# A change to a kernel

A Trainium2 kernel in raw Bass. Each change is traced through the code before it is run; then its result is given, and at the end why.

## The inputs

From the reference program:

~~~python
kernel_name = 'mk_xattn_ffn_d2_seqx_r4_f63f3b'
~~~

The reference program's inputs, by name, type and shape:

~~~text
x: float32 [32, 128, 256]
ctx_1024: float32 [32, 128, 256]
L0_xattn_Wq: float32 [256, 256]
L0_xattn_bq: float32 [256]
L0_xattn_Wk: float32 [256, 256]
L0_xattn_bk: float32 [256]
L0_xattn_Wv: float32 [256, 256]
L0_xattn_bv: float32 [256]
L0_xattn_Wo: float32 [256, 256]
L0_xattn_bo: float32 [256]
L0_ffn_w_freq_real: float32 [256, 256]
L0_ffn_w_freq_imag: float32 [256, 256]
L0_ffn_bias: float32 [256]
L1_xattn_w_qk: float32 [256, 512]
L1_xattn_b_qk: float32 [512]
L1_xattn_w_value: float32 [256, 256]
L1_xattn_b_value: float32 [256]
L1_xattn_w_off: float32 [256, 128]
L1_xattn_b_off: float32 [128]
L1_xattn_w_attw: float32 [256, 64]
L1_xattn_b_attw: float32 [64]
L1_xattn_w_out: float32 [256, 256]
L1_xattn_b_out: float32 [256]
L1_ffn_w_gate: float32 [768, 256]
L1_ffn_w_up: float32 [768, 256]
L1_ffn_w_down: float32 [256, 768]
~~~

## The kernel

This version passes the check below. Parts that the changes do not touch are left out, as marked.

~~~python
from contextlib import ExitStack
import numpy as np
import concourse.bass as bass
from concourse import mybir
# ... lines 5 to 10 stand in the diff
AX = mybir.AxisListType
B, L, D = 32, 128, 256
H, DH = 16, 16
DC = D // 128
NP = 4
TOPK = 4
I = 768
IC = I // 128
WBLK = 32
QUAD = 4
NQ = B // QUAD
# ... lines 22 to 25 left out
SLOTS = 4
TURN = 16
PAIRS = NQ * TURN
RING = 8
SUMS = PAIRS // 2
# ... lines 31 to 36 stand in the diff
DEQ = 2 * 3 * I * D // 128 // B
def constants():
    t = np.arange(L)
    f = np.arange(L // 2)
    w = 2 * np.pi * np.outer(t, f) / L
# ... lines 42 to 90 left out
def staggered(engine, n, steps):
    lag = max(k for k, _ in steps)
    head = lag + 2 + (lag % 2)
    turns = max(0, (n - head) // 2)
    def tick(t, parity, peeled):
        for k, step in steps:
            if not peeled or 0 <= t - k < n:
                step(t - k, (parity - k) % 2)
    for t in range(head):
        tick(t, t % 2, True)
    if turns:
        with engine.Fori(0, turns) as i:
            for u in range(2):
                tick(i * 2 + (head + u), u, False)
    for t in range(head + 2 * turns, n + lag):
        tick(t, t % 2, True)
def late(b, k):
    return not isinstance(b, int) or b >= k
def by_group(engine, tick):
    last = B // GRP
# ... lines 111 to 113 left out
    with engine.Fori(2, last) as g:
# ... lines 115 to 119 left out
def by_quad(engine, step):
    for t in range(2):
        step(t, t)
    with engine.Fori(1, NQ // 2 - 1) as i:
# ... lines 124 to 127 left out
def before_last(t):
    return not isinstance(t, int) or t < NQ - 1
def lagging(g, j, lag):
    b = g * GRP + (j - lag)
    return b if not isinstance(b, int) or 0 <= b < B else None
def is_group(g):
    return not isinstance(g, int) or 0 <= g < B // GRP
def at(b, n=1):
    return bass.ds(b, n) if not isinstance(b, int) else slice(b, b + n)
def build(nc, x, ctx_in, wq, wk, wv, wo, bq, bk, bv, bo, wfr, wfi, bf, wval, bval, woff, boff,
          watt, batt, wout, bout, wgate, wup, wdown, c_big, c_four, c_small, c_sel, c_mask, c_col, out):
# ... lines 139 to 144 stand in the diff
        def sb(name, shape, dt=F32, scope=ctx):
            return scope.enter_context(nc.sbuf_tensor(name, shape, dt))
        pair = [ctx.enter_context(nc.psum_tensor(f"pair{i}", [128, 2, 512], F32)) for i in range(4)]
        bank = [pair[i // 2][:, i % 2, :] for i in range(8)]
        big = sb("big", [128, 7, 128])
# ... lines 150 to 154 left out
        half = sb("half", [128, B])
        sampling = ExitStack()
        down_a = sb("down_a", [128, 2, QUAD * L], F32, sampling)
        sampling.close()
        xn = sb("xn", [128, 2, D])
# ... lines 160 to 179 stand in the diff
        small_f = sb("small_f", [3, 2, 128])
        small = sb("small", [3, 2, 128], BF16)
        dc3, ones3 = small[:, 0, :], small[:, 1, :]
        idn16 = sb("idn16", [128, 128], BF16)
        mask = sb("mask", [QUAD * H, D + QUAD])
# ... lines 185 to 187 left out
        after0 = ExitStack()
        parts_place = ExitStack()
        parts = sb("parts", [128, GRP * H, STRIPE], BF16, parts_place)
        parts_place.close()
        vz = sb("vz", [128, 2, QUAD, D], F32, after0)
        attT = sb("attT", [128, DC, QUAD * L], F32, after0)
        after0.close()
# ... lines 195 to 199 left out
        lay0 = ExitStack()
        c_sb = sb("c_sb", [128, B, D], F32, lay0)
        split = ExitStack()
# ... lines 203 to 205 left out
        split.close()
        vhat = sb("vhat", [128, B, D], F32, lay0)
        cst = sb("cst", [128, 2, D], F32, lay0)
        fold_place = ExitStack()
        pqT = sb("pqT", [128, 2, DC, D], F32, fold_place)
        fold_place.close()
# ... lines 212 to 217 left out
        setup = ExitStack()
        wnat = sb("wnat", [128, 4, DC, D], F32, setup)
        onat = sb("onat", [128, DC, 2 * HP], F32, setup)
        setup.close()
# ... lines 222 to 230 left out
        four_place = ExitStack()
# ... lines 232 to 236 left out
        lay0.close()
        lay1 = ExitStack()
        ctx_place = ExitStack()
        rows = sb("rows", [128, NQ, SLOTS, QUAD * L], BF16, ctx_place)
        ctx_place.close()
# ... lines 242 to 247 left out
        weigh = ExitStack()
# ... lines 249 to 256 left out
        weigh.close()
        sample = ExitStack()
# ... lines 259 to 263 left out
        sample.close()
        lay1.close()
# ... lines 266 to 284 left out
            sem("xn2_ready"), sem("tr2_done"), sem("tr2_copied"), sem("mm2_done"), sem("x2_done"))
        stored = sem("stored")
        load_g, deq_step, gw_turned, gw_kept = sem("load_g"), sem("deq_step"), sem("gw_turned"), sem("gw_kept")
        xn4_done, ends_done, xq_ready, xq_turned, xq_kept = (
# ... lines 289 to 298 stand in the diff
        v63_mm, v63_kept = sem("v63_mm"), sem("v63_kept")
        wstep, logit_ready, exp_done = sem("wstep"), sem("logit_ready"), sem("exp_done")
        ccx_ready, w63_ready = sem("ccx_ready"), sem("w63_ready")
        load_sel, sel_ready = sem("load_sel"), sem("sel_ready")
# ... lines 303 to 308 left out
        attT_copied, out_mm, x3_done, vz_clear, vz_ready = (
            sem("attT_copied"), sem("out_mm"), sem("x3_done"), sem("vz_clear"), sem("vz_ready"))
        parts_clear, summed = sem("parts_clear"), sem("summed")
        def at_seq(b):
# ... lines 313 to 320 stand in the diff
        turned_parts = parts[:].rearrange("p (b n h) s -> p b n (h s)", b=GRP, n=SLOTS)
        def tile_of(n, i):
            q, c, flip, pp, a = n // 16, n // 8 % 2, n // 4 % 2, n // 2 % 2, n % 2
            r = a ^ flip
# ... lines 325 to 327 left out
        def keep_rows(engine, g, u):
            engine.wait_ge(parts_turned, g * 2 + u + 1)
            for n in range(SLOTS):
                out_rows = rows[:, at(g * 2 + u), n, :].rearrange("p o t -> p (o t)")
                if u == 0:
                    nc.scalar.activation(out_rows, bank[4 + n], ACT.Copy).then_inc(rows_kept[0], 1)
# ... lines 334 to 338 left out
        def _(sp):
            for i in range(8):
                sp.dma_start(x_sb[:, i * XL:(i + 1) * XL, :], xr[:, i * XL:(i + 1) * XL, :]).then_inc(load_x[i], 16)
            for i in range(8):
                sp.dma_start(c_sb[:, i * XL:(i + 1) * XL, :], cr[:, i * XL:(i + 1) * XL, :]).then_inc(load_ctx[i], 16)
            sp.wait_ge(bias_split, 4)
# ... lines 345 to 350 stand in the diff
                sp.dma_start(outr[:, i * 2:(i + 1) * 2, :], x_sb[:, i * 2:(i + 1) * 2, :]).then_inc(stored, 16)
            sp.wait_ge(stored, 16 * (B // 2))
        @block.gpsimd
        def _(pool):
# ... lines 355 to 361 left out
            def stage_ctx(b, s):
                if late(b, 2):
                    pool.wait_ge(ft_done, b - 1)
                nc.gpsimd.tensor_copy(cst[:, s, :], c_sb[:, at(b), :]).then_inc(ctx_staged, 1)
            def stage_pairs(first, last):
                for i in range(-(-first * 2 // XL), last * 2 // XL):
                    pool.wait_ge(load_ctx[i], 16)
                with pool.Fori(first, last) as k:
# ... lines 370 to 381 left out
            def product_b(b, s):
                if late(b, 2):
                    pool.wait_ge(inv_done, b - 1)
                nc.gpsimd.tensor_tensor(
                    ab[:, s, 1, :].rearrange("p (h d) -> p h d", h=H),
                    vhat[:, at(b), :].rearrange("p o (h d) -> p (o h) d", h=H),
                    what[:, 1, at(b * H, H)].unsqueeze(2).broadcast_to([128, H, DH]),
                    ALU.mult).then_inc(pb_done, 1)
            pool.wait_ge(what_done, 2)
            staggered(pool, B, [(0, product_b)])
            rstd_pow(2)
            rstd_pow(3)
            def stage_ctx1(b, s):
                if late(b, 2):
                    pool.wait_ge(tr3_done, b - 1)
                nc.gpsimd.tensor_copy(cst1[:, s, :], c_sb[:, at(b), :]).then_inc(ctx1_staged, 1)
            def tick_pool(g, j):
# ... lines 399 to 401 left out
                if j == 1 and is_group(g - 2):
                    pool.wait_ge(mid_done, g - 1)
                    nc.gpsimd.tensor_tensor(part_rows(2), ccx_rows, part_rows(1), ALU.subtract).then_inc(lo_done, 1)
# ... lines 405 to 413 left out
            def part_heads(q, c):
                if q:
                    pool.wait_ge(taken, (q - 1) * 8 + c * 4 + 4)
                for r in range(2):
                    def heads(a):
                        return a[:, :, c * 128:(c + 1) * 128].rearrange("p b (m r d) -> p b m r d", r=2, d=DH)[:, :, :, r, :]
                    nc.gpsimd.tensor_copy(heads(vz[:, r]), heads(v_sb[:, at(q * QUAD, QUAD), :])).then_inc(vz_ready, 1)
            def edge(q):
                if q:
                    pool.wait_ge(edge_used, 2 * q)
                nc.gpsimd.tensor_tensor(v63m[:], v63[:, at(q), :].rearrange("p o d -> p (o d)"), mask[:, 0:D], ALU.mult).then_inc(edge_ready, 1)
                nc.gpsimd.tensor_tensor(w63m[:], w63T[:, at(q), :].broadcast_to([QUAD * H, QUAD, L]),
                                        mask[:, D:].unsqueeze(2).broadcast_to([QUAD * H, QUAD, L]), ALU.mult).then_inc(edge_ready, 1)
# ... lines 427 to 444 left out
            def widen(t, s, before=0):
                if before or late(t, 2):
                    pool.wait_ge(hid_mm, (before + t - 1) * IC)
                if not before:
                    pool.wait_ge(xq_kept, (t + 1) * QUAD)
                nc.gpsimd.tensor_copy(xqs[:, s], xqT[:, :, at_tokens(t)]).then_inc(xqs_ready, 1)
            for t in range(2):
                widen(t, t)
# ... lines 453 to 466 stand in the diff
            act.dma_start(small_f[:], c_small).then_inc(load_c, 16)
            for i, w in enumerate((wq, wk, wv, wo)):
                act.dma_start(wnat[:, i], w.rearrange("(c p) d -> p c d", p=128)).then_inc(load_w, 16)
            for name, src in (("bq", bq), ("bk", bk), ("bv", bv), ("bo", bo), ("bf", bf), ("bval", bval), ("bout", bout)):
# ... lines 471 to 487 left out
            for i in range(4):
                act.wait_ge(wt_done, i + 1)
                nc.scalar.activation(wT[:, i], bank[i][:].rearrange("p (c o) -> p c o", c=DC), ACT.Copy).then_inc(wt_copied, 1)
            def copy_ft(b, s):
                act.wait_ge(ft_done, b + 1)
                if late(b, 2):
                    act.wait_ge(proj_done, b - 1)
                nc.scalar.activation(ft_sb[:, s].rearrange("p c t -> p (c t)"), bank[s][:], ACT.Copy).then_inc(ft_copied, 1)
            def copy_qv(b, s):
                act.wait_ge(proj_done, b + 1)
                if late(b, 2):
                    act.wait_ge(prod_done, b - 1)
                nc.scalar.activation(q_sb[:, s, :], bank[2 + s][:, 0:D], ACT.Copy).then_inc(q_copied, 1)
                nc.scalar.activation(vhat[:, at(b), :].rearrange("p o d -> p (o d)"), bank[4 + s][:, 0:D], ACT.Copy).then_inc(v_copied, 1)
            staggered(act, B, [(0, copy_ft), (1, copy_qv)])
            for i in range(2):
                act.wait_ge(fold_mm, i + 1)
                nc.scalar.activation(pqT[:, i], bank[4 + i][:].rearrange("p (c o) -> p c o", c=DC), ACT.Copy).then_inc(fold_copied, 1)
# ... lines 506 to 508 left out
            nc.scalar.activation(fold[:], bank[6][:].rearrange("p (c o) -> p c o", c=DC), ACT.Copy).then_inc(fold_copied, 1)
            for i in range(9):
                act.wait_ge(gw_turned, i + 1)
                nc.scalar.activation((wgT, wuT, wdT)[i // 3][:].rearrange("p c o -> p (c o)")[:, (i % 3) * 512:(i % 3 + 1) * 512],
                                     bank[6 + i % 2][:], ACT.Copy).then_inc(gw_kept, 1)
            act.wait_ge(wtr_done, 1)
            nc.scalar.activation(wcol[:], bank[1][:], ACT.Copy).then_inc(wcol_done, 1)
            for i in range(2):
                act.wait_ge(what_mm, i + 1)
                nc.scalar.activation(what[:, i, :], bank[2 + i][:], ACT.Copy).then_inc(what_done, 1)
            def copy_oT(b, s):
# ... lines 520 to 522 left out
                nc.scalar.activation(oT[:, s].rearrange("p c t -> p (c t)"), bank[4 + s][:, 0:D], ACT.Copy).then_inc(oT_copied, 1)
            staggered(act, B, [(0, copy_oT)])
            def copy_tr2(b, s):
# ... lines 526 to 528 left out
                nc.scalar.activation(tr_sb[:, s].rearrange("p c t -> p (c t)"), bank[s][:, 0:D], ACT.Copy).then_inc(tr2_copied, 1)
            staggered(act, B, [(0, copy_tr2)])
            def copy_tr3(b, s):
# ... lines 532 to 534 left out
                nc.scalar.activation(tr_sb[:, s].rearrange("p c t -> p (c t)"), bank[s][:, 0:D], ACT.Copy).then_inc(tr3_copied, 1)
                cT = bank[s][:, D:].rearrange("p (c t) -> p c t", c=DC)
                nc.scalar.activation(cdup[:, s].rearrange("p c (g j) -> p c g j", g=2),
                                     cT[:, :, JH:].unsqueeze(2).broadcast_to([128, DC, 2, JH]), ACT.Copy).then_inc(tr3_copied, 1)
                nc.scalar.activation(ctx63[:, :, at(b * H, H)], cT[:, :, JH - 1:JH].broadcast_to([128, DC, H]), ACT.Copy).then_inc(tr3_copied, 1)
            def keep_v(b, s):
                act.wait_ge(mm3_done, b + 1)
                nc.scalar.activation(v_sb[:, at(b), :].rearrange("p o d -> p (o d)"), bank[2 + s][:, 0:D], ACT.Copy).then_inc(v_kept, 1)
            act.wait_ge(load_sel, 16)
            nc.scalar.activation(sel[:], sel_f[:], ACT.Copy).then_inc(sel_ready, 1)
            act.wait_ge(sel_ready, 1)
            def tick_act(g, j):
# ... lines 547 to 552 left out
                if is_group(g - 1):
# ... lines 554 to 556 left out
                    if j == 6:
# ... lines 558 to 560 left out
                        nc.scalar.activation(part_rows(0), ccx_rows, ACT.Copy).then_inc(hi_done, 1)
                if is_group(g - 2):
                    if j == 0:
                        act.wait_ge(res_done, g - 1)
                        nc.scalar.activation(part_rows(1), ccx_rows, ACT.Copy).then_inc(mid_done, 1)
                    if j == 3:
                        keep_rows(act, g - 2, 0)
                if isinstance(g, int) and g == B // GRP and j == 4:
                    for q in range(NQ):
                        act.wait_ge(v63_mm, q + 1)
                        nc.scalar.activation(v63[:, q, :], bank[q % 2][0:QUAD * H, 0:D], ACT.Copy).then_inc(v63_kept, 1)
            by_group(act, tick_act)
            act.wait_ge(w63_turned, 1)
            for u in range(2):
                nc.scalar.activation(w63T[:].rearrange("p (g u) t -> p g u t", u=2)[:, :, u, :],
                                     bank[0][u * QUAD * H:(u + 1) * QUAD * H, :].rearrange("p (g t) -> p g t", t=L), ACT.Copy).then_inc(w63_kept, 1)
# ... lines 577 to 586 left out
            def keep_attT(q, c):
# ... lines 588 to 590 left out
                nc.scalar.activation(attT[:, c, :], bank[4 + c][:], ACT.Copy).then_inc(attT_copied, 1)
# ... lines 592 to 594 left out
            def keep_xq(b, s):
                act.wait_ge(xq_turned, b + 1)
                nc.scalar.activation(xqT[:, :, at_seq(b)], bank[s][:, 0:D].rearrange("p (c t) -> p c t", c=DC),
                                     ACT.Copy, bias=-MAGIC).then_inc(xq_kept, 1)
            def keep_gate(t):
                for oc in range(IC):
                    act.wait_ge(hid_mm, t * IC + oc + 1)
                    nc.scalar.activation(wide[:, oc, at_tokens(t)], bank[2 + oc][:], ACT.Copy).then_inc(hid_kept, 1)
            def keep_quad(t, u):
                if before_last(t):
                    for k in range(QUAD):
                        keep_xq((t + 1) * QUAD + k, k % 2)
                keep_gate(t)
# ... lines 608 to 644 stand in the diff
                nc.scalar.activation(hid[:, 2 + s], wide[:, :, at_seq(b)], ACT.Identity, scale=unit[:, 4, 3:4], bias=unit[:, 7, 0:1]).then_inc(o_round, 1)
            act.wait_ge(unit_step, 1 + 5 * 5)
            staggered(act, B, [(0, round_o)])
        @block.tensor
        def _(pe):
            mm = nc.tensor.matmul
            pe.wait_ge(load_c, 32)
            pe.wait_ge(load_w, 16 * 4)
            for i in range(4):
                for oc in range(DC):
                    for dc in range(DC):
                        last = nc.tensor.transpose(bank[i][:, dc * D + oc * 128:dc * D + oc * 128 + 128],
                                                   wnat[:, i, oc, dc * 128:(dc + 1) * 128], IDN)
# ... lines 658 to 661 left out
            def transform(b, s):
                pe.wait_ge(xn_ready, b + 1)
                pe.wait_ge(ctx_staged, b + 1)
                if late(b, 2):
                    pe.wait_ge(ft_copied, b - 1)
                for c in range(DC):
                    mm(bank[s][:, c * 128:(c + 1) * 128], xn[:, s, c * 128:(c + 1) * 128], FWD, start=True, stop=True)
                for c in range(DC):
                    last = mm(bank[s][:, D + c * 128:D + (c + 1) * 128], cst[:, s, c * 128:(c + 1) * 128], FWD,
                              start=True, stop=True)
                last.then_inc(ft_done, 1)
            def project(b, s):
                pe.wait_ge(ft_copied, b + 1)
                if late(b, 2):
                    pe.wait_ge(prod_done, b - 1)
                    pe.wait_ge(v_copied, b - 1)
                mm(bank[2 + s][:], dc3, bias3[:, BAT["bq"]:BAT["bq"] + 2 * D], start=True, stop=False)
                for i in range(2):
                    for c in range(DC):
                        mm(bank[2 + s][:, i * D:(i + 1) * D], ft_sb[:, s, i * DC + c, :], wT[:, i, c, :],
                           start=False, stop=(i == 1 and c == DC - 1))
                mm(bank[4 + s][:, 0:D], dc3, bias3[:, BAT["bv"]:BAT["bv"] + D], start=True, stop=False)
                for c in range(DC):
                    last = mm(bank[4 + s][:, 0:D], ft_sb[:, s, DC + c, :], wT[:, 2, c, :], start=False, stop=(c == DC - 1))
                last.then_inc(proj_done, 1)
            staggered(pe, B, [(0, transform), (1, project)])
            pe.wait_ge(sab_done, B)
            for k in range(4):
                mm(bank[0][:, k * L:(k + 1) * L], sab[:, 0, k * 128:(k + 1) * 128], MA, start=True, stop=False)
                last = mm(bank[0][:, k * L:(k + 1) * L], sab[:, 1, k * 128:(k + 1) * 128], MB, start=False, stop=True)
# ... lines 692 to 714 left out
            for i in range(9):
                if i >= 2:
                    pe.wait_ge(gw_kept, i - 1)
                for k in range(4):
                    w, c, oc, width = blocks[i * 4 + k]
# ... lines 720 to 727 left out
            for i, m in enumerate((FWD, SWP)):
                mm(bank[2 + i][:], m, wcol[:], start=True, stop=True).then_inc(what_mm, 1)
# ... lines 730 to 833 left out
            def down_sides(n):
                for i in range(2):
# ... lines 836 to 838 left out
                    mm(bank[6 + i], sel[g:g + 32, pp, 1, :], rows[g:g + 32, q, c * 2 + a, :], start=True, stop=True).then_inc(down_mm, 1)
            def take(k):
# ... lines 841 to 843 left out
                for tile in ([n] if k < SUMS - 2 else [n - 2, n]):
# ... lines 845 to 848 left out
                    for b in range(QUAD):
                        for i in range(2):
                            q, c, r, pp, a, m, g = tile_of(tile, i)
                            h = c * 128 + 32 * m
                            last = mm(bank[4 + c][32 * m:32 * m + 32, b * 128:(b + 1) * 128], vz[:, r, b, h:h + 32],
# ... lines 854 to 856 left out
            def project_att(q, i):
# ... lines 858 to 860 left out
                mm(bank[5][:].rearrange("p (b d) -> p b d", b=2), ones3,
                   bias3[:, BAT["bout"]:BAT["bout"] + D].unsqueeze(1).broadcast_to([3, 2, D]), start=True, stop=False)
                for b in range(2):
                    for c in range(DC):
                        last = mm(bank[5][:, b * D:(b + 1) * D], attT[:, c, (2 * i + b) * L:(2 * i + b + 1) * L], wout_sb[:, c, :],
                                  start=False, stop=(b == 1 and c == DC - 1))
                last.then_inc(out_mm, 1)
            def clear_att(q, c):
# ... lines 869 to 874 left out
                mm(bank[4 + c], v63m[:, c * 128:(c + 1) * 128], w63m[:].rearrange("p b t -> p (b t)"),
# ... lines 876 to 897 left out
            def spread_peak(n):
                pe.wait_ge(peak_col, n + 1)
                nc.tensor.transpose(bank[0][:, 0:128], unit[:, n, 0:1].broadcast_to([128, 128]), IDN).then_inc(peak_spread, 1)
            spread_peak(0)
            def turn_xq(b, s):
                pe.wait_ge(xq_ready, b + 1)
                if late(b, 2):
                    pe.wait_ge(xq_kept, b - 1)
# ... lines 906 to 941 stand in the diff
                    pe.wait_ge(y_done, b - 1)
# ... lines 943 to 949 stand in the diff
        def _(dve):
            V = nc.vector
            def moments(b):
                V.bn_stats(stats[:, at(b), :].rearrange("p o s -> p (o s)"), x_sb[:, at(b), :].rearrange("p o d -> p (o d)")).then_inc(bn_done, 1)
            def split_biases():
# ... lines 955 to 958 left out
                V.tensor_tensor(bres[:], brow[:], split3[0], ALU.subtract).then_inc(bias_split, 1)
# ... lines 960 to 962 left out
                V.tensor_tensor(split3[2], bres[:], split3[1], ALU.subtract).then_inc(bias_split, 1)
            def ln_variance(n, part):
# ... lines 965 to 970 left out
                V.tensor_tensor(r1, me, mo, ALU.subtract).then_inc(ln_step, 1)
                V.tensor_tensor(r2, ve, vo, ALU.add).then_inc(ln_step, 1)
                dve.wait_ge(ln_step, k + 2)
                V.scalar_tensor_tensor(r3, r1, 0.25, r1, ALU.mult, ALU.mult).then_inc(ln_step, 1)
                dve.wait_ge(ln_step, k + 4)
                V.scalar_tensor_tensor(r2, r2, 1.0 / D, r3, ALU.mult, ALU.add).then_inc(ln_step, 1)
                dve.wait_ge(ln_step, k + 5)
                V.tensor_scalar(r4, r2, LN_EPS, None, ALU.add).then_inc(ln_step, 1)
            def ln_finish(n):
# ... lines 980 to 983 left out
                V.scalar_tensor_tensor(nmr[:], lnt[:, 0, :], -0.5, rstd[:], ALU.mult, ALU.mult).then_inc(ln_ready, 1)
                dve.wait_ge(ln_ready, n)
            def normalise(b, s, ready):
                V.tensor_scalar(xn[:, s, :], x_sb[:, at(b), :].rearrange("p o d -> p (o d)"), rstd[:, at(b)], nmr[:, at(b)],
                                ALU.mult, ALU.add).then_inc(ready, 1)
# ... lines 989 to 998 left out
            def dequantise(b, s):
                def after(j):
                    if j or late(b, 1):
# ... lines 1002 to 1005 left out
                peaks, scale, inverse = (dsc[:, j, :] for j in range(3))
                def spread(a):
                    return a.unsqueeze(2).broadcast_to([128, DEQ // WBLK, WBLK])
                if s == 0:
# ... lines 1010 to 1012 left out
                    V.tensor_reduce(peaks, w, AX.X, ALU.max, apply_absolute_value=True).then_inc(deq_step, 1)
                    after(1)
                    V.tensor_scalar(scale, peaks, 1.0 / WMAX, 1e-12, ALU.mult, ALU.max).then_inc(deq_step, 1)
                    after(2)
                    V.reciprocal(inverse, scale).then_inc(deq_step, 1)
                    after(3)
                    V.tensor_tensor(w, w, spread(inverse), ALU.mult).then_inc(deq_step, 1)
                else:
                    after(0)
                    V.tensor_scalar(w, w, MAGIC, MAGIC, ALU.add, ALU.subtract).then_inc(deq_step, 1)
# ... lines 1023 to 1025 left out
                    V.tensor_tensor(w, w, spread(scale), ALU.mult).then_inc(deq_step, 2)
# ... lines 1027 to 1030 left out
            def products(b, s):
# ... lines 1032 to 1037 left out
                V.tensor_tensor(ab[64:128, s, 1, :], q[64:128], k[0:64], ALU.mult).then_inc(prod_done, 1)
            def head_sums(b, s):
                dve.wait_ge(prod_done, b + 1)
                V.tensor_reduce(sab[:, :, at(b * H, H)], ab[:, s].rearrange("p a (h d) -> p a h d", h=H), AX.X, ALU.add).then_inc(sab_done, 1)
# ... lines 1042 to 1051 left out
            V.tensor_tensor(w4[:], top8[:, :, 0:TOPK], top8[:, :, 0:1].broadcast_to([128, 4, TOPK]), ALU.subtract).then_inc(d4_ready, 1)
# ... lines 1053 to 1055 left out
            V.tensor_reduce(z4[:, 0, :], w4[:], AX.X, ALU.add).then_inc(dve_b, 1)
# ... lines 1057 to 1059 left out
            V.tensor_tensor(w4[:], w4[:], z4[:, 1, :].unsqueeze(2).broadcast_to([128, 4, TOPK]), ALU.mult).then_inc(dve_b, 1)
            for k in range(4):
# ... lines 1062 to 1070 left out
                V.tensor_reduce(wrow[:, k, :], hot[:].rearrange("p i t -> p t i"), AX.X, ALU.add).then_inc(wrow_done, 1)
            def product_a(b, s):
                if late(b, 2):
                    dve.wait_ge(inv_done, b - 1)
                V.tensor_tensor(ab[:, s, 0, :].rearrange("p (h d) -> p h d", h=H),
                                vhat[:, at(b), :].rearrange("p o (h d) -> p (o h) d", h=H),
                                what[:, 0, at(b * H, H)].unsqueeze(2).broadcast_to([128, H, DH]),
                                ALU.mult).then_inc(pa_done, 1)
# ... lines 1079 to 1108 left out
            def sampling_weights(g, j):
# ... lines 1110 to 1121 left out
                if j == 1:
                    dve.wait_ge(off_kept, (g + 1) * GRP)
                    after(0)
                    V.tensor_reduce(ts[:, 0, :].rearrange("p (b h) -> p b h", b=GRP), att4, AX.X, ALU.max).then_inc(wstep, 1)
# ... lines 1126 to 1128 left out
                    V.tensor_tensor(point(te[:]), att4, heads(ts[:, 0, :]), ALU.subtract).then_inc(logit_ready, 1)
                if j == 2:
                    after(2)
                    V.tensor_scalar(tx[:], tx[:], 1.0, L / 2.0, ALU.add, ALU.mult).then_inc(wstep, 1)
                    after(3)
                    V.tensor_scalar(ty[:], ty[:], 1.0, 1.0, ALU.min, ALU.add).then_inc(wstep, 1)
                if j == 3:
                    after(4)
                    V.tensor_scalar(tx[:], tx[:], 0.5, None, ALU.subtract).then_inc(wstep, 1)
                    after(5)
                    V.tensor_scalar(ty[:], ty[:], 1.0, -0.5, ALU.subtract, ALU.mult).then_inc(wstep, 1)
                    after(6)
                    V.tensor_scalar(td[:], tx[:], -1.0, JH * 1.0, ALU.mult, ALU.add).then_inc(wstep, 1)
                if j == 4:
                    dve.wait_ge(exp_done, g + 1)
                    V.tensor_reduce(ts[:, 1, :].rearrange("p (b h) -> p b h", b=GRP), point(te[:]), AX.X, ALU.add).then_inc(wstep, 1)
                    after(9)
                    V.reciprocal(ts[:, 2, :], ts[:, 1, :]).then_inc(wstep, 1)
                if j == 5:
                    after(10)
                    V.tensor_tensor(point(te[:]), point(te[:]), heads(ts[:, 2, :]), ALU.mult).then_inc(wstep, 1)
# ... lines 1150 to 1152 left out
                    V.scalar_tensor_tensor(ccx[:, :, 1, :], blocks(ty[:]), 1.0, blocks(te[:]), ALU.add, ALU.mult).then_inc(wstep, 1)
                    after(12)
                    V.tensor_tensor(ccx[:, :, 0, :], ccx[:, :, 1, :], blocks(tx[:]), ALU.mult).then_inc(ccx_ready, 1)
                if j == 6:
                    V.scalar_tensor_tensor(blocks(tc[:]), blocks(td[:]), 0.0, ccx[:, :, 1, :], ALU.max, ALU.mult).then_inc(wstep, 1)
                    after(13)
                    V.tensor_reduce(w63[:, at(g * GRP * H, GRP * H)].rearrange("p (b h) -> p b h", b=GRP), point(tc[:]), AX.X, ALU.add).then_inc(w63_ready, 1)
                if j == 7:
                    dve.wait_ge(hi_done, g + 1)
                    V.tensor_tensor(ccx_rows, ccx_rows, part_rows(0), ALU.subtract).then_inc(res_done, 1)
# ... lines 1163 to 1201 left out
            def two_ends(q, i, k):
                dve.wait_ge(x3_done, 2 * q + i + 1)
                two = q * QUAD + 2 * i
                V.tensor_reduce(ends[:, k, at(two, 2)], x_sb[:, at(two, 2), :], AX.X, (ALU.max, ALU.min)[k]).then_inc(ends_done, 1)
# ... lines 1206 to 1215 left out
            V.memset(unit[:, 5:8, :], 1.0).then_inc(unit_step, 1)
            dve.wait_ge(unit_step, 1)
            V.memset(unit[:, 7, 0:1], MAGIC)
            dve.wait_ge(ends_done, B)
            for k in range(2):
                V.tensor_tensor(lnt[:, k, :], ends[:, k, :], rstd[:], ALU.mult).then_inc(ends_done, 1)
# ... lines 1222 to 1225 left out
            V.tensor_reduce(peak[:, 0, 0:1], ends[:], AX.XY, ALU.max, apply_absolute_value=True).then_inc(ends_done, 1)
            def make_unit(n, count):
                V.tensor_reduce(unit[:, n, 0:1], peak[:, n, 0:count], AX.X, ALU.max).then_inc(peak_col, 1)
                dve.wait_ge(peak_spread, n + 1)
                V.tensor_reduce(unit[:, n, 1:2], bank[0][:, 0:128], AX.X, ALU.max).then_inc(peak_all, 1)
                dve.wait_ge(peak_all, n + 1)
                raw = unit[:, 5, n:n + 1]
                k = n * 5 + 1
                V.tensor_tensor(unit[:, n, 4:5], unit[:, n, 1:2], raw, ALU.mult).then_inc(unit_step, 1)
                dve.wait_ge(unit_step, k + 1)
                V.tensor_scalar(unit[:, n, 2:3], unit[:, n, 4:5], 1.0 / QMAX, 1e-12, ALU.mult, ALU.max).then_inc(unit_step, 1)
                dve.wait_ge(unit_step, k + 2)
                V.reciprocal(unit[:, n, 5:6], unit[:, n, 2:3]).then_inc(unit_step, 1)
                dve.wait_ge(unit_step, k + 3)
                V.tensor_tensor(unit[:, n, 3:4], unit[:, n, 5:6], raw, ALU.mult).then_inc(unit_step, 1)
                if n == 0:
                    V.tensor_copy(unit[:, 5, 1:3], unit[:, 0, 2:3].broadcast_to([128, 2])).then_inc(unit_step, 1)
                elif n == 1:
                    V.tensor_scalar(unit[:, 5, 3:4], unit[:, 1, 2:3], 1.0 / 65536, None, ALU.mult).then_inc(unit_step, 1)
                elif n == 3:
                    V.tensor_tensor(unit[:, 5, 4:5], unit[:, 3, 2:3], unit[:, 2, 2:3], ALU.mult).then_inc(unit_step, 1)
                else:
                    V.tensor_copy(unit[:, 6, n:n + 1], unit[:, n, 2:3]).then_inc(unit_step, 1)
                dve.wait_ge(unit_step, k + 5)
            dve.wait_ge(ends_done, B + 5)
            make_unit(0, 1)
            def norm4(b, s):
                if late(b, 2):
                    dve.wait_ge(xq_ready, b - 1)
                V.tensor_scalar(xn4[:, s, :], x_sb[:, at(b), :].rearrange("p o d -> p (o d)"), rstd[:, at(b)], nmr[:, at(b)],
                                ALU.mult, ALU.add).then_inc(xn4_done, 1)
            def quantise_x(b, s):
                dve.wait_ge(xn4_done, b + 1)
                if late(b, 2):
                    dve.wait_ge(xq_turned, b - 1)
                V.tensor_scalar(xn[:, s, :], xn4[:, s, :], unit[:, 0, 3:4], MAGIC, ALU.mult, ALU.add).then_inc(xq_ready, 1)
            def peak_gate(t):
                dve.wait_ge(hid_kept, (t + 1) * IC)
                V.tensor_reduce(peak[:, 1, at(t)], wide[:, :, at_tokens(t)], AX.XY, ALU.max, apply_absolute_value=True).then_inc(hid_peak, 1)
# ... lines 1265 to 1270 left out
            def peak_quad(t, u):
                if before_last(t):
                    quantise_quad(t + 1)
                if late(t, 1):
                    peak_gate(t - 1)
            quantise_quad(0)
            by_quad(dve, peak_quad)
# ... lines 1278 to 1317 stand in the diff
                    dve.wait_ge(down_out, b - 1)
                V.tensor_scalar(hid[:, s], hid[:, 2 + s], MAGIC, None, ALU.subtract).then_inc(o_whole, 1)
            def add_y(b, s):
                dve.wait_ge(down_out, b + 1)
                xb = x_sb[:, at(b), :].rearrange("p o d -> p (o d)")
                V.scalar_tensor_tensor(xb, bank[s][:, 0:D], unit[:, 4, 2:3], xb, ALU.mult, ALU.add).then_inc(y_done, 1)
            staggered(dve, B, [(0, whole_hidden), (2, add_y)])
# ... lines 1325 to 1328 left out
def kernel(**inputs):
# ... lines 1330 to 1334 left out
    for name, a in named:
        arrays[f"in_{name}_dram"] = a
        args.append(nc.dram_tensor(f"in_{name}_dram", a.shape, mybir.dt.from_np(a.dtype), kind="ExternalInput").ap())
    args.append(nc.dram_tensor("out_0_dram", (B, L, D), F32, kind="ExternalOutput").ap())
    build(nc, *args)
    return _run(nc, [arrays], core_ids=[0]).results[0]["out_0_dram"]
~~~

## The check

Each version is built for the chip and then run in the instruction-level simulator with its race detector on. The run must end, and the outputs must be finite and agree with the reference within bounds. A version can fail by a data race, a semaphore race, a deadlock, NaN or inf, wrong values, a read of memory that it has not written, or a refusal by the build. The simulator fills memory that was never written with NaN and refuses most reads of bytes that still belong to an earlier tile.

## Change 1, to the kernel above

~~~diff
--- before.py
+++ after.py
@@ -5,6 +5,7 @@
 F32 = mybir.dt.float32
 BF16 = mybir.dt.bfloat16
 I16 = mybir.dt.int16
+U16 = mybir.dt.uint16
 U32 = mybir.dt.uint32
 ALU = mybir.AluOpType
 ACT = mybir.ActivationFunctionType
@@ -31,6 +32,8 @@
 JH = L // 2
 LN_EPS = 1e-5
 LN_PARTS = (slice(0, 28), slice(28, B))
+HALVES = 2 * NQ
+UPS = 3 * NQ
 MAGIC = 1.5 * 2.0 ** 23
 QMAX = 32767.0
 WMAX = 7.0
@@ -139,6 +142,7 @@
     xr = x.rearrange("b l d -> l b d")
     cr = ctx_in.rearrange("b l d -> l b d")
     outr = out.rearrange("b l d -> l b d")
+    up_far = nc.dram_tensor("up_far", (128, NQ, IC, QUAD * L), F32, kind="Internal").ap()
     with ExitStack() as ctx:
         def sem(name):
             return ctx.enter_context(nc.semaphore(name))
@@ -160,20 +164,28 @@
         tr_sb = sb("tr_sb", [128, 2, DC, 128])
         peak = sb("peak", [128, 5, 64])
         unit = sb("unit", [128, 8, 8])
+        sq_place = ExitStack()
+        sq = sb("sq", [128, 2, IC, 256], U16, sq_place)
+        sq_place.close()
+        upq_place = ExitStack()
+        upq = sb("upq", [128, 2, IC, 256], I16, upq_place)
+        upq_place.close()
         wgT = sb("wgT", [128, DC, I])
         wuT = sb("wuT", [128, DC, I])
         wdT = sb("wdT", [128, IC, D])
         x_sb = sb("x_sb", [128, B, D])
         ffn = ExitStack()
         wide = sb("wide", [128, IC, B * L], F32, ffn)
+        up_place = ExitStack()
+        ups = sb("ups", [128, 3, IC, QUAD * L], F32, up_place)
+        g2q = sb("g2q", [128, 4, IC, 256], I16, up_place)
+        up_place.close()
         xqT = sb("xqT", [128, DC, B * L], I16, ffn)
         xqs = sb("xqs", [128, 2, DC, QUAD * L], F32, ffn)
-        sig_place = ExitStack()
-        sig = sb("sig", [128, 2, IC, 256], F32, sig_place)
-        sig_place.close()
-        up_place = ExitStack()
-        ups = sb("ups", [128, 2, IC, QUAD * L], F32, up_place)
-        up_place.close()
+        gq_place = ExitStack()
+        gq = sb("gq", [128, 4, IC, 256], I16, gq_place)
+        up_stage = sb("up_stage", [128, 3, 2, QUAD * L], F32, gq_place)
+        gq_place.close()
         hid = sb("hid", [128, 4, IC, 128], F32, ffn)
         xn4 = sb("xn4", [128, 2, D], F32, ffn)
         ffn.close()
@@ -289,10 +301,11 @@
             sem("xn4_done"), sem("ends_done"), sem("xq_ready"), sem("xq_turned"), sem("xq_kept"))
         peak_col, peak_spread, peak_all, unit_step = sem("peak_col"), sem("peak_spread"), sem("peak_all"), sem("unit_step")
         xqs_ready, hid_mm, hid_kept, hid_peak = sem("xqs_ready"), sem("hid_mm"), sem("hid_kept"), sem("hid_peak")
-        up_peak, up_round, up_whole = sem("up_peak"), sem("up_round"), sem("up_whole")
-        g_round, g_whole, sig_done, sig_round, sig_whole, g2_done, g2_peak = (
-            sem("g_round"), sem("g_whole"), sem("sig_done"), sem("sig_round"), sem("sig_whole"), sem("g2_done"), sem("g2_peak"))
-        g2_round, o_done, o_peak = sem("g2_round"), sem("o_done"), sem("o_peak")
+        up_peak, up_kept = sem("up_peak"), sem("up_kept")
+        up_stored, up_back = [sem(f"up_stored{i}") for i in range(3)], [sem(f"up_back{i}") for i in range(3)]
+        gate_whole, sig_done, sig_whole, g2_done, g2_peak = (
+            sem("gate_whole"), sem("sig_done"), sem("sig_whole"), sem("g2_done"), sem("g2_peak"))
+        up_whole, g2_whole, o_done, o_peak = sem("up_whole"), sem("g2_whole"), sem("o_done"), sem("o_peak")
         o_round, o_whole, down_out, y_done = sem("o_round"), sem("o_whole"), sem("down_out"), sem("y_done")
         ctx1_staged, xn3_ready, tr3_done, tr3_copied = sem("ctx1_staged"), sem("xn3_ready"), sem("tr3_done"), sem("tr3_copied")
         mm3_done, v_kept, off_kept = sem("mm3_done"), sem("v_kept"), sem("off_kept")
@@ -313,8 +326,10 @@
             return bass.ds(b * L, L) if not isinstance(b, int) else slice(b * L, (b + 1) * L)
         def at_tokens(t):
             return bass.ds(t * QUAD * L, QUAD * L) if not isinstance(t, int) else slice(t * QUAD * L, (t + 1) * QUAD * L)
-        def at_piece(t):
-            return bass.ds(t * 256, 256) if not isinstance(t, int) else slice(t * 256, (t + 1) * 256)
+        def gate_half(h):
+            return wide[:, :, h * 256:(h + 1) * 256]
+        def ups_before(h):
+            return range(3 * h // 2, 3 * (h + 1) // 2)
         ccx_rows = ccx[:].rearrange("p n k t -> p n (k t)")
         def part_rows(k):
             return parts[:, :, k * SIDES:(k + 1) * SIDES]
@@ -345,6 +360,18 @@
             sp.dma_start(bias3[:], bpart[:]).then_inc(bias_placed, 16)
             sp.wait_ge(wo_done, B)
             sp.dma_start(sel_f[:], c_sel).then_inc(load_sel, 16)
+            for p in range(UPS):
+                sp.wait_ge(up_kept, p + 1)
+                sp.dma_start(up_far[:, p // 3, 2 * (p % 3):2 * (p % 3) + 2, :], up_stage[:, p % 3]).then_inc(up_stored[p % 3], 16)
+            sp.wait_ge(hid_mm, 2 * NQ * IC)
+            for t in range(NQ):
+                for j in range(3):
+                    sp.wait_ge(up_stored[j], 16 * (t + 1))
+                if t == 2:
+                    sp.wait_ge(g2_done, HALVES)
+                if t >= 3:
+                    sp.wait_ge(up_whole, 2 * (t - 2))
+                sp.dma_start(ups[:, t % 3], up_far[:, t]).then_inc(up_back[t % 3], 16)
             sp.wait_ge(x3_done, 2 * NQ)
             for i in range(B // 2):
                 sp.wait_ge(y_done, (i + 1) * 2)
@@ -453,14 +480,36 @@
             with pool.Fori(1, NQ // 2) as i:
                 for u in range(2):
                     widen(i * 2 + u, u)
-            with pool.Fori(0, NQ // 2) as i:
-                for u in range(2):
-                    widen(i * 2 + u, u, NQ)
+            def whole_gate(h):
+                if h >= 4:
+                    pool.wait_ge(g2_done, h - 3)
+                nc.gpsimd.tensor_scalar(gq[:, h % 4], gate_half(h), unit[:, 1, 3:4], None, ALU.mult).then_inc(gate_whole, 1)
+            def whole_sigmoid(h):
+                pool.wait_ge(sig_done, h + 1)
+                if h >= 2:
+                    pool.wait_ge(g2_done, h - 1)
+                nc.gpsimd.tensor_scalar(sq[:, h % 2], gate_half(h), 65536.0, None, ALU.mult).then_inc(sig_whole, 1)
             for t in range(2):
-                widen(t, t, 2 * NQ)
-            with pool.Fori(1, NQ // 2) as i:
-                for u in range(2):
-                    widen(i * 2 + u, u, 2 * NQ)
+                widen(t, t, NQ)
+            pool.wait_ge(unit_step, 1 + 2 * 5)
+            whole_gate(0)
+            for h in range(HALVES):
+                if h + 1 < HALVES:
+                    whole_gate(h + 1)
+                whole_sigmoid(h)
+                if h % 2 == 1 and h // 2 + 2 < NQ:
+                    widen(h // 2 + 2, h // 2 % 2, NQ)
+            def whole_up(h):
+                t = h // 2
+                if h % 2 == 0:
+                    pool.wait_ge(up_back[t % 3], 16 * (t // 3 + 1))
+                if h >= 2:
+                    pool.wait_ge(o_done, h - 1)
+                nc.gpsimd.tensor_scalar(upq[:, h % 2], ups[:, t % 3, :, h % 2 * 256:(h % 2 + 1) * 256], unit[:, 2, 3:4], None, ALU.mult).then_inc(up_whole, 1)
+            pool.wait_ge(g2_done, HALVES)
+            pool.wait_ge(unit_step, 1 + 3 * 5)
+            for h in range(HALVES):
+                whole_up(h)
         @block.scalar
         def _(act):
             act.dma_start(big[:], c_big).then_inc(load_c, 16)
@@ -608,37 +657,29 @@
             for k in range(QUAD):
                 keep_xq(k, k % 2)
             by_quad(act, keep_quad)
-            def round_gate(t, s):
-                g = wide[:, :, at_piece(t)]
-                nc.scalar.activation(g, g, ACT.Identity, scale=unit[:, 1, 3:4], bias=unit[:, 7, 0:1]).then_inc(g_round, 1)
-            def whole_gate(t, s):
-                act.wait_ge(g_round, t + 1)
-                g = wide[:, :, at_piece(t)]
-                nc.scalar.activation(g, g, ACT.Copy, bias=-MAGIC).then_inc(g_whole, 1)
-            def sigmoid(t, s):
-                act.wait_ge(g_whole, t + 1)
-                if late(t, 2):
-                    act.wait_ge(g2_done, t - 1)
-                nc.scalar.activation(sig[:, s], wide[:, :, at_piece(t)], ACT.Sigmoid, scale=unit[:, 1, 2:3]).then_inc(sig_done, 1)
-            def round_sigmoid(t, s):
-                act.wait_ge(sig_done, t + 1)
-                nc.scalar.activation(sig[:, s], sig[:, s], ACT.Copy, scale=65536.0, bias=MAGIC).then_inc(sig_round, 1)
+            def keep_up(p):
+                act.wait_ge(hid_mm, NQ * IC + 2 * p + 2)
+                if p >= 3:
+                    act.wait_ge(up_stored[p % 3], 16 * (p // 3))
+                    act.wait_ge(up_peak, p - 2)
+                nc.scalar.activation(up_stage[:, p % 3], pair[1 + p % 3][:], ACT.Copy).then_inc(up_kept, 1)
+            def sigmoid(h):
+                act.wait_ge(gate_whole, h + 1)
+                nc.scalar.activation(gate_half(h), gq[:, h % 4], ACT.Sigmoid, scale=unit[:, 1, 2:3]).then_inc(sig_done, 1)
             act.wait_ge(unit_step, 1 + 2 * 5)
-            staggered(act, 2 * NQ, [(0, round_gate), (2, whole_gate), (5, round_sigmoid), (4, sigmoid)])
-            def round_up(t, s):
-                if late(t, 2):
-                    act.wait_ge(o_done, t - 1)
-                for oc in range(IC):
-                    act.wait_ge(hid_mm, (2 * NQ + t) * IC + oc + 1)
-                    nc.scalar.activation(ups[:, s, oc, :], bank[2 + oc][:], ACT.Identity,
-                                         scale=unit[:, 2, 3:4], bias=unit[:, 7, 0:1]).then_inc(up_round, 1)
-            def round_g2(t, s):
-                if isinstance(t, int) and t == 0:
-                    act.wait_ge(unit_step, 1 + 4 * 5)
-                g = wide[:, :, at_tokens(t)]
-                nc.scalar.activation(g, g, ACT.Identity, scale=unit[:, 3, 3:4], bias=unit[:, 7, 0:1]).then_inc(g2_round, 1)
-            act.wait_ge(unit_step, 1 + 3 * 5)
-            staggered(act, NQ, [(0, round_up), (0, round_g2)])
+            for h in range(HALVES):
+                for p in ups_before(h):
+                    keep_up(p)
+                sigmoid(h)
+            def whole_g2(h):
+                if h >= 4:
+                    act.wait_ge(o_done, h - 3)
+                nc.scalar.activation(g2q[:, h % 4], gate_half(h), ACT.Copy, scale=unit[:, 3, 3:4]).then_inc(g2_whole, 1)
+            for j in range(3):
+                act.wait_ge(up_stored[j], 16 * NQ)
+            act.wait_ge(unit_step, 1 + 4 * 5)
+            for h in range(HALVES):
+                whole_g2(h)
             def round_o(b, s):
                 if late(b, 2):
                     act.wait_ge(o_whole, b - 1)
@@ -906,36 +947,41 @@
                 for c in range(DC):
                     last = nc.tensor.transpose(bank[s][:, c * 128:(c + 1) * 128], xn[:, s, c * 128:(c + 1) * 128], IDN)
                 last.then_inc(xq_turned, 1)
-            def hidden(t, s, w, before, freed):
-                pe.wait_ge(xqs_ready, before + t + 1)
+            def hidden(t, s):
+                pe.wait_ge(xqs_ready, t + 1)
                 for oc in range(IC):
-                    if oc == 3 and isinstance(t, int) and t == 0 and before == NQ:
-                        pe.wait_ge(xq_kept, B)
-                        spread_peak(1)
                     if late(t, 1):
-                        pe.wait_ge(freed, (t - 1) * IC + oc + 1)
+                        pe.wait_ge(hid_kept, (t - 1) * IC + oc + 1)
                     for c in range(DC):
-                        last = mm(bank[2 + oc][:], w[:, c, oc * 128:(oc + 1) * 128], xqs[:, s, c, :], start=(c == 0), stop=(c == DC - 1))
+                        last = mm(bank[2 + oc][:], wgT[:, c, oc * 128:(oc + 1) * 128], xqs[:, s, c, :], start=(c == 0), stop=(c == DC - 1))
                     last.then_inc(hid_mm, 1)
             def gate_quad(t, u):
                 if before_last(t):
                     for k in range(QUAD):
                         turn_xq((t + 1) * QUAD + k, k % 2)
-                hidden(t, u, wgT, 0, hid_kept)
+                hidden(t, u)
             for k in range(QUAD):
                 turn_xq(k, k % 2)
             by_quad(pe, gate_quad)
-            for k, freed, last_freed in ((1, up_peak, hid_kept), (2, up_round, up_peak)):
-                pe.wait_ge(last_freed, NQ * IC)
-                if k == 2:
-                    spread_peak(2)
-                for t in range(2):
-                    hidden(t, t, wuT, k * NQ, freed)
-                    if k == 2 and t == 0:
-                        spread_peak(3)
-                with pe.Fori(1, NQ // 2) as i:
-                    for u in range(2):
-                        hidden(i * 2 + u, u, wuT, k * NQ, freed)
+            def up_pair(p):
+                t, j = p // 3, p % 3
+                if j == 0:
+                    pe.wait_ge(xqs_ready, NQ + t + 1)
+                if t:
+                    pe.wait_ge(up_kept, p - 2)
+                else:
+                    pe.wait_ge(hid_kept, (NQ - 1) * IC + 2 * j + 2)
+                for oc in (2 * j, 2 * j + 1):
+                    for c in range(DC):
+                        last = mm(bank[2 + oc], wuT[:, c, oc * 128:(oc + 1) * 128], xqs[:, t % 2, c, :], start=(c == 0), stop=(c == DC - 1))
+                    last.then_inc(hid_mm, 1)
+            for p in range(UPS):
+                if p == 2:
+                    pe.wait_ge(xq_kept, B)
+                    spread_peak(1)
+                up_pair(p)
+            spread_peak(2)
+            spread_peak(3)
             def down_product(b, s):
                 pe.wait_ge(o_whole, b + 1)
                 if late(b, 2):
@@ -943,7 +989,7 @@
                 for ic in range(IC):
                     last = mm(bank[s][:, 0:D], hid[:, s, ic, :], wdT[:, ic, :], start=(ic == 0), stop=(ic == IC - 1))
                 last.then_inc(down_out, 1)
-            pe.wait_ge(up_round, NQ * IC)
+            pe.wait_ge(up_kept, UPS)
             spread_peak(4)
             staggered(pe, B, [(0, down_product)])
         @block.vector
@@ -1278,40 +1324,40 @@
             peak_gate(NQ - 1)
             dve.wait_ge(hid_peak, NQ)
             make_unit(1, NQ)
-            def peak_up(t, s):
-                for j in range(IC // 2):
-                    dve.wait_ge(hid_mm, NQ * IC + t * (IC // 2) + j + 1)
-                    V.tensor_reduce(peak[:, 2, at(t * (IC // 2) + j)], bank[2 + s * (IC // 2) + j][:], AX.X, ALU.max,
-                                    apply_absolute_value=True).then_inc(up_peak, 1)
-            def whole_sigmoid(t, s):
-                dve.wait_ge(sig_round, t + 1)
-                V.tensor_scalar(sig[:, s], sig[:, s], MAGIC, 65535.0, ALU.subtract, ALU.min).then_inc(sig_whole, 1)
-            def gated(t, s):
-                dve.wait_ge(sig_whole, t + 1)
-                g = wide[:, :, at_piece(t)]
-                V.scalar_tensor_tensor(g, sig[:, s], 0.0, g, ALU.max, ALU.mult).then_inc(g2_done, 1)
-            def peak_gated(t, s):
-                dve.wait_ge(g2_done, t + 1)
-                V.tensor_reduce(peak[:, 3, at(t)], wide[:, :, at_piece(t)], AX.XY, ALU.max, apply_absolute_value=True).then_inc(g2_peak, 1)
-            staggered(dve, 2 * NQ, [(0, peak_up), (1, gated), (0, whole_sigmoid), (2, peak_gated)])
-            dve.wait_ge(up_peak, NQ * IC)
-            make_unit(2, NQ * IC)
-            dve.wait_ge(g2_peak, 2 * NQ)
-            make_unit(3, 2 * NQ)
-            def whole_up(t, s):
-                dve.wait_ge(up_round, (t + 1) * IC)
-                V.tensor_scalar(ups[:, s], ups[:, s], MAGIC, None, ALU.subtract).then_inc(up_whole, 1)
-            def hidden_product(t, s):
-                dve.wait_ge(up_whole, t + 1)
-                dve.wait_ge(g2_round, t + 1)
-                g = wide[:, :, at_tokens(t)]
-                V.scalar_tensor_tensor(g, g, MAGIC, ups[:, s], ALU.subtract, ALU.mult).then_inc(o_done, 1)
-            def peak_product(t, s):
-                dve.wait_ge(o_done, t + 1)
-                V.tensor_reduce(peak[:, 4, at(t)], wide[:, :, at_tokens(t)], AX.XY, ALU.max, apply_absolute_value=True).then_inc(o_peak, 1)
-            staggered(dve, NQ, [(0, whole_up), (0, hidden_product), (1, peak_product)])
-            dve.wait_ge(o_peak, NQ)
-            make_unit(4, NQ)
+            def peak_up(p):
+                dve.wait_ge(up_kept, p + 1)
+                V.tensor_reduce(peak[:, 2, p:p + 1], up_stage[:, p % 3], AX.XY, ALU.max, apply_absolute_value=True).then_inc(up_peak, 1)
+            def gated(h):
+                dve.wait_ge(sig_whole, h + 1)
+                V.tensor_tensor(gate_half(h), sq[:, h % 2], gq[:, h % 4], ALU.mult).then_inc(g2_done, 1)
+            def peak_gated(h):
+                dve.wait_ge(g2_done, h + 1)
+                V.tensor_reduce(peak[:, 3, h:h + 1], gate_half(h), AX.XY, ALU.max, apply_absolute_value=True).then_inc(g2_peak, 1)
+            for h in range(HALVES):
+                for p in ups_before(h):
+                    peak_up(p)
+                gated(h)
+                if h:
+                    peak_gated(h - 1)
+            dve.wait_ge(up_peak, UPS)
+            make_unit(2, UPS)
+            peak_gated(HALVES - 1)
+            dve.wait_ge(g2_peak, HALVES)
+            make_unit(3, HALVES)
+            def hidden_product(h):
+                dve.wait_ge(up_whole, h + 1)
+                dve.wait_ge(g2_whole, h + 1)
+                V.tensor_tensor(gate_half(h), upq[:, h % 2], g2q[:, h % 4], ALU.mult).then_inc(o_done, 1)
+            def peak_product(h):
+                dve.wait_ge(o_done, h + 1)
+                V.tensor_reduce(peak[:, 4, h:h + 1], gate_half(h), AX.XY, ALU.max, apply_absolute_value=True).then_inc(o_peak, 1)
+            for h in range(HALVES):
+                hidden_product(h)
+                if h:
+                    peak_product(h - 1)
+            peak_product(HALVES - 1)
+            dve.wait_ge(o_peak, HALVES)
+            make_unit(4, HALVES)
             def whole_hidden(b, s):
                 dve.wait_ge(o_round, b + 1)
                 if late(b, 2):
~~~

### Trace

1. Hunks in order.
 - Constants: `U16`, `HALVES` = 16, `UPS` = 24.
 - DRAM `up_far` (128, 8, 6, 512) F32, Internal.
 - SBUF: `sq` and `upq` are placed over `wgT`; `ups` grows to three slots; `g2q`, `gq` and `up_stage` are new; `sig` goes.
 - Semaphores: `up_kept`, three `up_stored`, three `up_back`, `gate_whole` and `g2_whole` come; `up_round`, `g_round`, `g_whole`, `sig_round` and `g2_round` go.
 - `gate_half` and `ups_before` replace `at_piece`.
 - SP: 24 stores and 8 loads.
 - Pool: one widen pass fewer, plus `whole_gate`, `whole_sigmoid`, `whole_up`.
 - ACT: `keep_up`, `sigmoid`, `whole_g2`.
 - PE: `up_pair`, one up pass instead of two, and the peak spreads moved.
 - DVE: `peak_up`, `gated`, `peak_gated`, `hidden_product`, `peak_product`.

2. Layout, in bytes after `wide`. `ups` slots: 0..12288, 12288..24576, 24576..36864; `g2q` 36864..49152. `xqT` 0..16384, `xqs` 16384..24576, `gq` 24576..36864, `up_stage` 36864..49152. `hid` 24576..36864, `xn4` 36864..38912. The old maximum was 24576 + 24576 = 49152, so there is no growth. `sq` and `upq` are 6144 each, exactly the size of `wgT`. The aliases to order include ups0/1 with xqT/xqs, ups2 with gq and hid, g2q with up_stage, up_stage with xn4, sq/upq with wgT.

3. Does the pool refill `xqs` too early? `widen(0,0,8)` waits `hid_mm` 42, so gate quad 6 has been read from slot 0. `widen(1,1,8)` waits 48. After h=1, `widen(2,0,8)` waits 54, which is up quad 0 complete. After h=11, `widen(7,1,8)` waits 84, which is up quad 5 complete in slot 1. `xqs_ready` ends at 16, and `up_pair` asks for 8+t+1. The counts agree.

4. PSUM. Pair p writes banks 2+2j and 3+2j, which is `pair[1+j]`, the tile that `keep_up` reads. At t=0 the wait is `hid_kept` 42+2j+2. At p=3 it is `up_kept` 1, so pair 0 has been copied; at p=23 it is 21, so pair 20. `keep_up(p)` waits `hid_mm` 48+2p+2, and each pair adds two. One ACT read covers two banks, which the Trainium skill's advanced-details page allows on TRN2. The peak reduction now reads SBUF, so DVE reads only bank 0. No collision appears.

5. `up_stage` reuse. p=3 waits `up_stored[0]` 16 and `up_peak` 1, so both readers of slot 0 are done. p=23 waits `up_stored[2]` 112 and `up_peak` 21, again both readers of pair 20. Could two DMAs feed one semaphore at once? Store p+3 follows `keep_up(p+3)`, which has waited for store p's full count. Never two, so the DMA page's warning about shared counts does not apply. The first write over `xn4` follows `unit_step` 11, past every `quantise_x`.

6. Deadlock in the up/gate phase? `ups_before` gives [0], [1,2], [3], [4,5], ..., [22,23], 24 in all.
 - Start: the pool widens quads 0 and 1, then waits `unit_step` 11. PE runs pairs 0 and 1 and then `spread_peak(1)`, which needs only DVE's `peak_col`. `make_unit(1)` finishes.
 - Middle: ACT h=4 runs `keep_up(6)`, which needs quad 2, widened at the end of pool h=1. That needs `sig_done` 2, from ACT h=1. It also waits `up_peak` 4, which is `peak_up(3)` at DVE h=2, after `gated(1)`, which needs pool `whole_sigmoid(1)`. All of that lies behind ACT.
 - Pool `whole_gate(4)` waits `g2_done` 1. `whole_gate(15)` waits 12, while DVE's `gated(11)` needs `sig_whole` 12, issued by the pool at h=11. No cycle.

7. `gq`, `sq` and `wide`. `sigmoid(h)` overwrites the half after `gate_whole` h+1, so the pool has read it. `whole_sigmoid(h)` reads it after `sig_done` h+1, and `gated(h)` overwrites it after `sig_whole` h+1. `gq[h%4]` is rewritten by h+4 after `g2_done` h+1, which also implies that the sigmoid's read is over. `sq[h%2]` is rewritten after `g2_done` h-1, so `gated(h-2)` is over. The first `sq` write is behind `unit_step` 11, so PE is done with `wgT`. `upq` waits `g2_done` 16.

8. SP loads. `hid_mm` 96 implies that all up matmuls and all 16 widens are over, so slots 0 and 1 are free. t=2 waits `g2_done` 16, which frees `gq`. t=3 waits `up_whole` 2, so both halves of quad 0 are read; t=7 waits 10, which frees quad 4 in slot 1. `up_far[:, t]` was written by three stores, and `up_stored[j]` 16(t+1) covers each. `up_back[t%3]` carries one load at a time, because the next needs `up_whole`. Shapes are [128,6,512] on both sides, and [128,2,512] for stores.

9. Second phase. ACT waits all stores at 128 and `unit_step` 21 before `g2q` covers `up_stage`; `unit_step` 21 includes `up_peak` 24. `g2q[h%4]` waits `o_done` h-3, and `upq[h%2]` waits `o_done` h-1. `hidden_product(h)` waits `up_whole` and `g2_whole` h+1. The last `peak_product(15)` waits `o_done` 16. `round_o` writes `hid` over slot 2 after `unit_step` 26, which implies `o_done` 16, hence `up_whole` 16 and every `up_back`. Closed.

10. Peaks and units. Columns reach 24 and 16 of 64, and the `make_unit` counts match. The ends are 11, 16, 21 and 26, as waited. `spread_peak(2)` and `(3)` follow all pairs; bank 0's previous read is over before DVE raises the next `peak_col`. `spread_peak(4)` has `up_kept` 24 and its `peak_col`.

11. Values. Rounding with MAGIC becomes a float-to-int16/uint16 conversion on output; the Trainium skill does not say how it rounds. Even truncation would shift values by one part in 32767 of the peak, which is small. The clamp `65535.0, ALU.min` is gone: 65536 arises only for a sigmoid within 2^-17 of 1, a gate near 12, unlikely after normalisation, and harmless if the conversion saturates. Scaled peaks land at 32767, within int16. `gated` multiplies U16 by I16; the VectorE page says that compute is FP32 with integers converted, as the old float product was. `hidden_product` is the same with I16 pairs.

12. Legality. The pool touches only SBUF. The pointer scalars are fp32 [128,1]. ACT `Copy` takes a pointer scale with an immediate bias, and the ScalarE page permits a scale as a pointer operand. The four extra semaphores against the 256 on the core, of which some are reserved, cannot be totalled from the printed lines, but growth is small. Whether left-out lines use `at_piece` is not shown.

13. Weighing. No ordering fault was found. The riskiest access is the load of `ups[:, 2]` over `gq`, closed by `sp.wait_ge(g2_done, HALVES)`. What remains is conversion rounding or saturation and builder acceptance of the mixed dtypes. The forecast is a pass.

Verdict before the run: it passes the check (chance of passing: 84 in 100).

### Result

The version passed the check. It also gave the right result on a Trainium2 chip.

## Why change 1 passed

A near version failed with a data race:

~~~text
PsumBankConflict: PSUM bank conflict (core 0): DVE READ(pair1) and the earlier Activation READ(pair1) both use PSUM bank 2, partitions 0-31, and nothing orders them: the earlier instruction is Activation instruction #727 and engine DVE is only synchronized with Activation instructions through #726.
Prior Instruction I-2550 : ACT Activation wait:S[hid_mm]>=50 out=[dt.float32@up_stage_set:[[3072, 128], [1, 1024]]] in=[dt.float32@pair1_set:[[1024, 128], [1, 1024]], 0, 1, 0] func=ActivationFunctionType.Copy  update:S[up_kept]++1
[cut]
~~~

From that version to this one:

~~~diff
--- before.py
+++ after.py
@@ -662,4 +662,5 @@
                 if p >= 3:
                     act.wait_ge(up_stored[p % 3], 16 * (p // 3))
+                    act.wait_ge(up_peak, p - 2)
                 nc.scalar.activation(up_stage[:, p % 3], pair[1 + p % 3][:], ACT.Copy).then_inc(up_kept, 1)
             def sigmoid(h):
@@ -968,5 +969,4 @@
                     pe.wait_ge(xqs_ready, NQ + t + 1)
                 if t:
-                    pe.wait_ge(up_peak, p - 2)
                     pe.wait_ge(up_kept, p - 2)
                 else:
@@ -990,5 +990,4 @@
                     last = mm(bank[s][:, 0:D], hid[:, s, ic, :], wdT[:, ic, :], start=(ic == 0), stop=(ic == IC - 1))
                 last.then_inc(down_out, 1)
-            pe.wait_ge(up_peak, UPS)
             pe.wait_ge(up_kept, UPS)
             spread_peak(4)
@@ -1327,6 +1326,6 @@
             make_unit(1, NQ)
             def peak_up(p):
-                dve.wait_ge(hid_mm, NQ * IC + 2 * p + 2)
-                V.tensor_reduce(peak[:, 2, p:p + 1], pair[1 + p % 3][:], AX.XY, ALU.max, apply_absolute_value=True).then_inc(up_peak, 1)
+                dve.wait_ge(up_kept, p + 1)
+                V.tensor_reduce(peak[:, 2, p:p + 1], up_stage[:, p % 3], AX.XY, ALU.max, apply_absolute_value=True).then_inc(up_peak, 1)
             def gated(h):
                 dve.wait_ge(sig_whole, h + 1)
~~~

The easiest place to break was the pair that ACT copies and DVE measures. In the near version `keep_up(0)` and `peak_up(0)` both waited for `hid_mm` 48 + 2 = 50 and both read `pair[1]`, banks 2 and 3, with no order between them. The message names exactly that: a DVE READ and an Activation READ of pair1 in bank 2, partitions 0-31, the ACT instruction waiting `S[hid_mm]>=50`. Two reads are enough. The PSUM page gives the rule that no two engines may use one bank and quadrant at once, ACT and DVE reads included.

Here `dve.wait_ge(up_kept, p + 1)` puts the reduction behind the copy, and its operand is `up_stage[:, p % 3]` in SBUF. Only ACT reads the up pairs, so PE needs only `pe.wait_ge(up_kept, p - 2)`.

The move gives `up_stage` a second reader beside the SP store. `act.wait_ge(up_peak, p - 2)` and `act.wait_ge(up_stored[p % 3], 16 * (p // 3))` hold its reuse: 1 and 16 at p = 3, 21 and 112 at p = 23. A version without that `up_peak` wait but with the SBUF read was not run.

The trace in hindsight. The forecast was right. Step 4 decided it ("The peak reduction now reads SBUF"), and step 5 closed the stage reuse that this creates. Step 6 is false in "which needs only DVE's `peak_col`": before `spread_peak(1)` PE also runs `pe.wait_ge(xq_kept, B)`, 32, which keeps its bank 0 write behind ACT's last `keep_xq`. That wait makes no cycle. Step 11 guessed at conversion rounding and at gates near 12; the result settles both for the tested inputs only. The pass also settles step 12's doubts about semaphore room and about left-out uses of `at_piece`, and step 13's about the builder accepting the mixed dtypes.

To carry over. When a change gives one PSUM tile readers on two engines, check that something orders the two reads, not only each read against the matmul. If one read moves to an SBUF copy, check that the copy's reuse waits for that new reader too.
